# A change to a kernel

A Trainium2 kernel in raw Bass. Each change is traced through the code before it is run; then its result is given, and at the end why.

## The inputs

From the reference program:

~~~python
kernel_name = 'mk_gnn_resnorm_d2_gnn_r32_619fd0'
~~~

The reference program's inputs, by name, type and shape:

~~~text
x: float32 [3125, 128]
src: int32 [100000]
dst: int32 [100000]
edge_weight: float32 [100000]
L0_gnn_Wm: float32 [257, 128]
L0_gnn_bm: float32 [128]
L0_gnn_W1: float32 [256, 128]
L0_gnn_b1: float32 [128]
L0_gnn_W2: float32 [128, 128]
L0_gnn_b2: float32 [128]
L1_gnn_W1l: float32 [256, 128]
L1_gnn_b1l: float32 [256]
L1_gnn_W1r: float32 [256, 128]
L1_gnn_W2l: float32 [128, 256]
L1_gnn_b2l: float32 [128]
L1_gnn_W2r: float32 [128, 256]
~~~

## The kernel

This version passes the check below. Parts that the changes do not touch are left out, as marked.

~~~python
import concourse.bass as bass
from concourse import mybir
from contextlib import ExitStack
P = 128
N = 3125
F = 128
HID2 = 256
E = 100000
NT = -(-N // P)
LASTN = N - (NT - 1) * P
SB = 256
NS = -(-E // SB)
LASTE = E - (NS - 1) * SB
NG = -(-NS // 2)
BB = -(-NS // P)
BLAST = NS - (BB - 1) * P
EW = 2 * NG * SB
W = 13
COLS = NT * W
AW = N + W
AWORDS = NT * AW // 2
HR = 4
GR = 4
MR = 2
WR = 2
RC = 16
XG = 4
NX = -(-NT // XG)
NODST = 4095
BIG = 1.7e38
EPS = 1e-5
SLACK = 32
NBL = -(-N // 512)
LATE = NT - 3
ORDER = (5, 0, 1, 2, 3, 4, 6)
STARTS = "a superbatch's first destination node, which is below N"
def size(t):
    return LASTN if t == NT - 1 else P
# ... lines 39 to 53 stand in the diff
    for j in range(5):
# ... lines 55 to 61 stand in the diff
    return len(supers(g)) * SB
def gnn_kernel(nc, x, src, dst, w, Wm, bm, W1, b1, W2, b2, W1lT, b1l, W1rT, W2lT, b2l, W2rT, out):
    f32, i32, bf16, f16 = mybir.dt.float32, mybir.dt.int32, mybir.dt.bfloat16, mybir.dt.float16
    ALU, ACT = mybir.AluOpType, mybir.ActivationFunctionType
    def dram(name, shape, dt=f32):
        return nc.dram_tensor(name, shape, dt, kind="Internal").ap()
    zs_d = dram("zs_d", [NT * P, F])
    x1_d = dram("x1_d", [NT * P, F])
    r_d = dram("r_d", [NT * P, F])
    g_d = dram("g_d", [NT * P, F])
    parts_d = dram("parts_d", [NT * P, 3 * F], bf16)
    zr_d = dram("zr_d", [2 * P, NT * P])
    scale_d = dram("scale_d", [1, NT * P])
    mask_d = dram("mask_d", [1, EW + SB], bf16)
    wp_d = dram("wp_d", [3, EW], bf16)
    ww_d = dram("ww_d", [3, F], bf16)
    run_d = dram("run_d", [EW, F])
    ctx = ExitStack()
    with ctx:
        def sb(name, shape, dt=f32):
            return ctx.enter_context(nc.sbuf_tensor(name, shape, dt))
        def sem(name):
            return ctx.enter_context(nc.semaphore(name))
        def carve(base, *shapes):
            at, views = 0, []
            for dt, *dims in shapes:
# ... lines 88 to 105 left out
            assert at <= base.shape[1], (at, base.shape)
            return views
        ident = sb("ident", [P, P])
        ones_b = sb("ones_b", [P, P], bf16)
        one_r = sb("one_r", [1, 1])
        eps = sb("eps", [P, 1])
        scale_c = sb("scale_c", [P, NT])
        large = sb("large", [P, 1], i32)
        cols = sb("cols", [P, 5])
        b2_c = sb("b2_c", [P, F])
        ww9 = sb("ww9", [P, F], bf16)
        w1a, w1b, wc, w2 = (sb(n, [P, F]) for n in ("w1a", "w1b", "wc", "w2"))
        w1r = sb("w1r", [P, HID2])
        st = sb("st", [P, 2, 6])
        mv = sb("mv", [P, 2, 2])
        sd = sb("sd", [P, 2])
        rs = sb("rs", [P, 2])
        bm_c, b1_c, c0_c, b1l_c = cols[:, 0:1], cols[:, 1:2], cols[:, 2:3], cols[:, 3:5]
        adj_w = sb("adj_w", [P, AWORDS])
        adj = adj_w[:, :].bitcast(bf16).rearrange("p (h n) -> p h n", n=AW)
        (xin, xT, zs_s, dst_i, src_i, w_s, dst_f, src_f, hi_i, hi_f, lo_f, rel, key_f, ends_f, key3_f, key2_f, res,
         wp_s, mask_s, io_i, num_i, num_f, dn_i, dn_f, bad, over, ws, wd, wdT, ww_row, ww_res, ww_p, none_s) = carve(
            adj_w,
            (f32, NT, F), (f32, NT * P), (f32, NT, F),
            (i32, BB, SB), (i32, BB, SB), (f32, BB, SB), (f32, BB, SB), (f32, BB, SB), (i32, BB, SB), (f32, BB, SB),
            (f32, BB, SB), (f32, BB, SB), (f32, BB, SB), (f32, BB, SB), (f32, BB, SB), (f32, BB, P), (f32, BB, SB),
# ... lines 132 to 138 stand in the diff
            area,
            (f32, AW), (f32, F), (f32, P), (bf16, P), (f32, P), (f32, P), (bf16, 3, F), (f32, 2, P), (f32, P), (bf16, WR, 512),
# ... lines 141 to 147 stand in the diff
        (_, x1g, gres, b2b, _, w1l, w2_0, gparts, late, w2_1, scT, zrT, hB) = carve(
            area,
            (f32, AW), (f32, 2, 2, F), (f32, 2, F), (f32, F), (f32, 384 - F), (f32, HID2), (f32, HID2),
            (bf16, NT, 3 * F), (bf16, NT - 20, 3 * F), (f32, HID2), (f32, 512), (f32, 2, 512), (f32, 2, 2, 512))
        w2lr = (w2_0, w2_1)
        def part(h):
            return gparts[:, h, :] if h < 20 else late[:, h - 20, :]
        xr_last = gparts[:, NT - 1, :].bitcast(f32)[:, 0:F]
        def x_rows(t):
            return xr_last if t == NT - 1 else xr
        hT_last = gparts[:, NT - 2, :].bitcast(f32)[:, 0:F]
        def hid(t):
            return hT_last if t == NT - 1 else hT
        rx, yv, yo = carve(area, (f32, 3, F), (f32, 3, F), (f32, 3, F))
        (q_idx, q_mask, q_wp, q_on, q_rows, q_S, q_carry, q_out, node_i, node, q_dst_i, q_dst, q_junk, q_acc, q_cnt, q_has, q_scl,
         q_end, q_e, q_x, q_xT, q_a, q_aT, q_h, q_y, q_o, q_r, q_wd, q_w1l, q_w2l, q_w2r, q_bm, q_b2l, q_one) = carve(
            adj_w,
            (i32, 2), (bf16, SB), (bf16, SB), (f32, SB), (f32, 2, F), (f32, SB), (f32, 1), (f32, 2, P), (i32, NT), (f32, NT),
            (i32, SB), (f32, SB), (f32, 2 * NT, SB), (f32, 2, NT), (f32, 2, NT), (f32, NT), (f32, NT),
            (i32, NT), (f32, F), (f32, F), (f32, P), (f32, F), (f32, P), (f32, 2, P), (f32, F), (f32, F), (f32, F),
            (f32, F), (f32, HID2), (f32, 2, F), (f32, 2, F), (f32, F), (f32, F), (f32, P))
        bank = [ctx.enter_context(nc.psum_tensor(f"bank{i}", [P, 512], f32)) for i in range(8)]
        T_BANK, S_BANK, L_BANK, A_BANK, M0, M1 = bank[0:2], bank[2], bank[3], bank[4:6], bank[6], bank[7]
        clean, consts, order = sem("clean"), sem("consts"), sem("order")
        l_x = [sem(f"l_x{i}") for i in range(4)]
        l_src, l_dst, l_w, l_next, l_starts, l_ws, l_par, l_ww = (
# ... lines 174 to 184 left out
        l_mask = [sem(f"l_mask{i}") for i in range(MR)]
        l_wp = [sem(f"l_wp{i}") for i in range(WR)]
        l_quad, piece_ps, acc_sb = sem("l_quad"), sem("piece_ps"), sem("acc_sb")
        t_ps, scanned, sT_ps, st_sb = sem("t_ps"), sem("scanned"), sem("sT_ps"), sem("st_sb")
        made, picked, ae_ps, ae_sb = sem("made"), sem("picked"), sem("ae_ps"), sem("ae_sb")
        l_xr, xr_sb, deg_ps, scale_sb, scale_st = (
            sem(n) for n in ("l_xr", "xr_sb", "deg_ps", "scale_sb", "scale_st"))
        v_ps, hid_sb, o_ps, y_sb, var_sb, sd_sb = (sem(n) for n in ("v_ps", "hid_sb", "o_ps", "y_sb", "var_sb", "sd_sb"))
# ... lines 193 to 203 left out
        q_begin, q_noded, q_noted, q_in = sem("q_begin"), sem("q_noded"), sem("q_noted"), [sem(f"q_in{q}") for q in range(3)]
        q_counted, q_tile = sem("q_counted"), [sem(f"q_tile{q}") for q in range(3)]
        q_got = [sem(f"q_got{q}") for q in range(3)]
        q_ends = [sem(f"q_ends{q}") for q in range(3)]
        q_pe, q_act, q_dve = sem("q_pe"), sem("q_act"), sem("q_dve")
        block = ctx.enter_context(nc.Block())
        IN, LANDED = 96, 32
        PE_RUN, ACT_RUN, DVE_RUN = 2 * NS, NS, 3 * NS + 1
        PE_TILE, ACT_TILE, DVE_TILE = (5, 3, 0), (4, 2, 1), (7, 2, 5)
        DVE_COUNT = 3 * NS + 5
        def pe_at(q):
            return q * PE_RUN + NT * sum(PE_TILE[:q])
        def act_at(q):
            return q * ACT_RUN + NT * sum(ACT_TILE[:q])
        def dve_at(q):
            return 1 + q * DVE_RUN + NT * sum(DVE_TILE[:q]) + (DVE_COUNT if q else 0)
        def by_shape(eng, usual, general):
            eng.wait_ge(large_ready, 1)
            is_large = eng.value_load(large[0:1, 0:1], min_val=0, max_val=P)
            with eng.If(is_large):
                general()
            with eng.Else():
                usual()
        def tiled(table, t, m):
            return table[t * P:(t + m) * P, :].rearrange("(t p) f -> p t f", p=P)
        def slots(k, off):
# ... lines 230 to 236 stand in the diff
        def pieces(k, off=0):
            return [(c, *p) for c, p in enumerate(PIECES) if p[0] + off == k]
        def width(j):
            return min(512, N - 512 * j)
        @block.sync
        def _(sp):
            for i in range(3):
                sp.dma_start(xin[:, 8 * i:8 * i + 8, :], tiled(x, 8 * i, 8)).then_inc(l_x[i], 16)
            sp.dma_start(xin[0:LASTN, NT - 1, :], x[(NT - 1) * P:N, :]).then_inc(l_x[3], 16)
            sp.dma_start(ws[:, :], Wm[F:2 * F, :]).then_inc(l_ws, 16)
            sp.dma_start(ww_row[0:1, :], Wm[2 * F:2 * F + 1, :]).then_inc(l_ww, 16)
            for tile, table in ((wd[:, :], Wm[0:F, :]), (w1a[:, :], W1[0:F, :]), (w1b[:, :], W1[F:2 * F, :]), (w2[:, :], W2),
                                (w1r[:, :], W1rT), (bm_c, bm.rearrange("(p o) -> p o", o=1)),
                                (b1_c, b1.rearrange("(p o) -> p o", o=1)), (b1l_c[:, 0:1], b1l[0:P].rearrange("(p o) -> p o", o=1)),
                                (b1l_c[:, 1:2], b1l[P:HID2].rearrange("(p o) -> p o", o=1)),
                                (b2_c[:, :], b2.rearrange("(o f) -> o f", o=1).broadcast_to([P, F]))):
                sp.dma_start(tile, table).then_inc(l_par, 16)
            sp.wait_ge(ww_ready, 1)
            sp.dma_start(ww_d.rearrange("a f -> (a f)").rearrange("(o n) -> o n", o=1),
                         ww_p[0:1, :, :].rearrange("p a f -> p (a f)")).then_inc(ww_stored, 16)
            def store_rows(j):
                t, m = XG * j, min(XG, NT - XG * j)
                sp.wait_ge(zs_sb, j + 1)
                if size(t) == P:
                    sp.dma_start(tiled(zs_d, t, m), zs_s[:, t:t + m, :]).then_inc(zs_st, 16)
                else:
# ... lines 263 to 292 left out
            def usual():
                def load_edges(g):
                    n, i = edges(g), g % MR
                    if g >= MR:
                        sp.wait_ge(scanned, g - MR + 1)
                    sp.dma_start(mask[:, i, 0:n], mask_d[0:1, 512 * g:512 * g + n].broadcast_to([P, n])).then_inc(l_mask[i], 16)
# ... lines 299 to 325 left out
                for k in range(NG + 5):
                    if k < NG:
# ... lines 328 to 340 left out
                sp.wait_ge(picked, NG)
                sp.wait_ge(t_ps, NG)
# ... lines 343 to 345 left out
                sp.wait_ge(ae_ps, NS)
# ... lines 347 to 477 left out
        def _(act):
# ... lines 479 to 495 left out
            nc.scalar.copy(src_f[:, :, :], src_i[:, :, :]).then_inc(src_f_ready, 1)
            act.wait_ge(l_dst, 48)
            nc.scalar.copy(dst_f[:, :, :], dst_i[:, :, :]).then_inc(dst_f_ready, 1)
            def copy_xT(j):
                a, b = 512 * j, min(512 * j + 512, N)
                act.wait_ge(x_T, j + 1)
                nc.scalar.copy(xT[:, a:b], bank[2 + j % 2][:, 0:b - a]).then_inc(x_sb, 1)
# ... lines 503 to 505 left out
            nc.scalar.copy(wp_s[:, 0, :, :], w_s[:, :, :]).then_inc(w_high, 1)
# ... lines 507 to 509 left out
            nc.scalar.copy(wp_s[:, 1, :, :], res[:, :, :]).then_inc(w_mid, 1)
            for j in range(4, NX):
                copy_xT(j)
            for n, (u, tile) in enumerate(((0, lo_n), (1, lo_n), (0, key_n), (1, key_n), (0, key3_n), (1, key3_n))):
                act.wait_ge(nat_T, n + 1)
                nc.scalar.copy(tile[:, u, 0:NS], bank[(6, 7, 0, 1)[n % 4]][:, 0:NS]).then_inc(nat_sb, 1)
            act.wait_ge(nat_T, 7)
            nc.scalar.copy(key2_n[:, 0:NS], bank[0][:, 0:NS]).then_inc(nat_sb, 1)
            act.wait_ge(wd_T, 1)
            nc.scalar.copy(wdT[:, :], bank[5][:, 0:P]).then_inc(wd_sb, 1)
            act.wait_ge(l_starts, 32)
            act.wait_ge(zs_st, 16 * NX)
            act.wait_ge(wp_st, 16 * 3 * BB)
            act.wait_ge(mask_st, 16 * (BB + 1))
            act.wait_ge(large_ready, 1)
            act.wait_ge(wc_sb, 1)
            def usual():
                starts = []
                def adjacent(g):
                    for s in supers(g):
                        if s % RC == 0:
                            starts[:] = nc.values_load_multi_w_load_instructions(
                                d0_r[:, s:min(s + RC, NS)], engines=[mybir.EngineType.Activation], min_val=0, max_val=N - 1,
                                skip_runtime_bounds_check_because=STARTS)[1]
                        at = starts[s % RC]
                        act.wait_ge(ae_ps, s + 1)
                        if s:
                            act.wait_ge(ae_sb, s)
                        nc.scalar.copy(adj[:, :, bass.ds(at, W)], A_BANK[s % 2][:, 0:COLS].rearrange("p (h w) -> p h w", w=W))
                        nc.scalar.copy(aggT[:, bass.ds(at, W)], A_BANK[s % 2][:, 384:384 + W]).then_inc(ae_sb, 1)
# ... lines 540 to 548 stand in the diff
                def root(t):
                    act.wait_ge(var_sb, t + 1)
                    nc.scalar.activation(sd[0:size(t), 0:1], mv[0:size(t), 0, 1:2], ACT.Sqrt, bias=eps[0:size(t), :]).then_inc(sd_sb, 1)
                def copy_x1T(t):
                    act.wait_ge(x1_T, t + 1)
                    if t:
                        act.wait_ge(zr_st, 16 * t)
                    nc.scalar.copy(zr[:, 0, 0:size(t)], M0[:, 384:384 + size(t)]).then_inc(x1T_sb, 1)
                def copy_zr(t):
                    act.wait_ge(zr_ps, t + 1)
                    for a in range(2):
                        last = nc.scalar.activation(zr[:, a, 0:size(t)], M1[:, (2 + a) * P:(2 + a) * P + size(t)], ACT.Identity, bias=b1l_c[:, a:a + 1])
# ... lines 561 to 569 stand in the diff
                        copy_x1T(t)
                    for t in tiles(k, 9):
                        root(t)
                    for t in tiles(k, 4):
                        copy_xr(t)
                def relu(i):
                    j = ORDER[i]
                    act.wait_ge(h1_pre, i + 1)
                    nc.scalar.activation(hB[:, i % 2, :, 0:width(j)], hB[:, i % 2, :, 0:width(j)], ACT.Relu).then_inc(h1_sb, 1)
                def of_pair(n, i):
                    t, m = PAIRS[n]
                    return gparts[0:size(t), t:t + m, i * F:(i + 1) * F]
                def split(n):
                    t, m = PAIRS[n]
                    k = size(t)
                    act.wait_ge(gr_ps, n + 1)
                    nc.scalar.copy(of_pair(n, 0), bank[5 + n % 3][0:k, 0:m * HID2].rearrange("p (t f) -> p t f", f=HID2)[:, :, 0:F]).then_inc(g_high, 1)
                    act.wait_ge(g_rest, n + 1)
                    nc.scalar.copy(of_pair(n, 1), gres[0:k, 0:m, :]).then_inc(g_mid, 1)
                for j in range(NBL + 1):
                    if j < NBL:
                        relu(j)
                    for n in pairs_of(j - 1):
                        split(n)
                for t in range(NT):
                    act.wait_ge(z_var, t + 1)
                    nc.scalar.activation(sd[0:size(t), t % 2:t % 2 + 1], mv[0:size(t), t % 2, 1:2], ACT.Sqrt,
                                         bias=eps[0:size(t), :]).then_inc(z_sd, 1)
            def general():
                def run(q, i):
                    act.wait_ge(q_pe, i * 2 + (pe_at(q) + 2))
                    nc.scalar.copy(q_out[:, :, :], bank[1][:, 0:SB].rearrange("p (u f) -> p u f", f=F)).then_inc(q_act, 1)
# ... lines 602 to 609 left out
                for t in range(NT):
                    k, at = size(t), pe_at(0) + PE_RUN + 5 * t
                    act.wait_ge(q_pe, at + 1)
                    nc.scalar.copy(q_xT[:, 0:k], bank[0][:, 0:k]).then_inc(q_act, 1)
                    act.wait_ge(q_pe, at + 3)
                    nc.scalar.copy(q_aT[:, 0:k], bank[2][:, 0:k]).then_inc(q_act, 1)
# ... lines 616 to 620 left out
                for t in range(NT):
                    k, at = size(t), pe_at(1) + PE_RUN + 3 * t
                    act.wait_ge(q_pe, at + 1)
                    nc.scalar.copy(q_xT[:, 0:k], bank[0][:, 0:k])
                    nc.scalar.copy(q_aT[:, 0:k], bank[2][:, 0:k]).then_inc(q_act, 1)
# ... lines 626 to 636 left out
        def _(pool):
# ... lines 638 to 640 left out
            nc.gpsimd.affine_select(out=ident[:, :], in_=ident[:, :], compare_op=ALU.not_equal, fill=1.0, base=0,
# ... lines 642 to 653 left out
            def usual():
                for g in range(GR, NG):
# ... lines 656 to 688 left out
        def _(dve):
# ... lines 690 to 698 left out
            nc.vector.memset(ident[:, :], 0.0).then_inc(clean, 1)
# ... lines 700 to 709 left out
            nc.vector.tensor_copy(i_rel[:, 0:W], io_i[:, 1:W + 1])
# ... lines 711 to 734 left out
            nc.vector.scalar_tensor_tensor(key_f[:, :, :], hi_f[:, :, :], float(W), rel[:, :, :], ALU.mult, ALU.add).then_inc(rows_ready[1], 1)
# ... lines 736 to 760 left out
            link(nc.vector.tensor_scalar(bad[:, 0, :], bad[:, 0, :], float(W - 1), None, ALU.is_gt))
            nc.vector.tensor_reduce(over[:, 0:1], bad[:, :, 0:BB - 1], mybir.AxisListType.XY, ALU.add)
            link(nc.vector.tensor_reduce(over[0:BLAST, 1:2], bad[0:BLAST, :, BB - 1:BB], mybir.AxisListType.XY, ALU.add))
            link(nc.vector.tensor_reduce(over[:, 3:4], over[:, 0:3], mybir.AxisListType.X, ALU.add))
            nc.vector.tensor_scalar(over[:, 3:4], over[:, 3:4], 1.0, None, ALU.min).then_inc(bad_ready, 1)
            dve.wait_ge(bad_ps, 1)
            nc.vector.tensor_copy(large[0:1, 0:1], bank[4][0:1, 0:1]).then_inc(large_ready, 1)
            dve.wait_ge(wc_ps, 1)
            nc.vector.tensor_copy(c0_c, bank[5][:, 256:257])
            nc.vector.tensor_copy(wc[:, :], bank[5][:, P:2 * P]).then_inc(wc_sb, 1)
            dve.wait_ge(nat_sb, 7)
            def usual():
                def one_hots(g):
                    for s in supers(g):
                        if s >= HR:
                            dve.wait_ge(ae_ps, s - HR + 2)
                        r = s % HR
                        for u in range(2):
                            nc.vector.tensor_scalar(hot_l[:, r, u, :], i_key[:, 0:P], lo_n[:, u, s:s + 1], None, ALU.is_equal)
                            nc.vector.tensor_scalar(hot_d[:, r, u, :], i_key[:, 0:COLS], key_n[:, u, s:s + 1], None, ALU.is_equal)
                        nc.vector.tensor_tensor(hot_x[:, r, 0:NT], i_hi[:, 0:NT], key2_n[:, s:s + 1].broadcast_to([P, NT]),
                                                ALU.is_equal).then_inc(made, 1)
                def pick(g):
                    if g >= 2:
                        dve.wait_ge(ae_ps, 2 * (g - 1))
                    lasts = key3_n[:, :, 2 * g:2 * g + 2].unsqueeze(3).broadcast_to([P, 2, 2, W])
                    near = i_rel[:, 0:W].unsqueeze(1).unsqueeze(1).broadcast_to([P, 2, 2, W])
                    nc.vector.tensor_tensor(sel[:, g % 2, :, :, :], near, lasts, ALU.is_equal).then_inc(picked, 1)
                def scan(g):
# ... lines 790 to 801 stand in the diff
                    dve.wait_ge(piece_ps, c + 1)
                    if c:
                        dve.wait_ge(acc_sb, c)
                    if first:
                        nc.vector.tensor_copy(acc, made_by[:, 0:n]).then_inc(acc_sb, 1)
                    else:
                        nc.vector.tensor_tensor(acc, made_by[:, 0:n], acc, ALU.add).then_inc(acc_sb, 1)
                def degrees(t):
                    k = size(t)
                    dve.wait_ge(xr_sb, t + 1)
                    if t:
                        dve.wait_ge(scale_st, 16 * t)
                    nc.vector.tensor_scalar(hasB[:, 0:k], M1[:, 0:k], 1.0, None, ALU.min)
                    link(nc.vector.tensor_scalar(scB[:, 0:k], M1[:, 0:k], 1.0, None, ALU.max))
                    nc.vector.reciprocal(scB[:, 0:k], scB[:, 0:k]).then_inc(scale_sb, 1)
                def hidden(t):
                    k = size(t)
                    dve.wait_ge(v_ps, t + 1)
                    if 0 < t < NT - 1:
                        dve.wait_ge(x1_st, 32 * t)
                    if t:
                        dve.wait_ge(x1_T, t)
                    h = tmp[:, 0:k]
                    link(nc.vector.scalar_tensor_tensor(h, M0[:, 0:k], c0_c, hasB[:, 0:k], ALU.add, ALU.mult))
                    link(nc.vector.tensor_tensor(h, h, M0[:, P:P + k], ALU.add))
                    nc.vector.tensor_scalar(hid(t)[:, 0:k], h, b1_c, 0.0, ALU.add, ALU.max).then_inc(hid_sb, 1)
                def stats(t):
                    k = size(t)
                    y = tmp[0:k, :]
                    dve.wait_ge(o_ps, t + 1)
                    nc.vector.tensor_copy(scale_c[0:k, t:t + 1], M0[0:k, 0:1])
                    nc.vector.tensor_tensor(y, M0[0:k, 2 * P:2 * P + F], x_rows(t)[0:k, :], ALU.add).then_inc(y_sb, 1)
                    dve.wait_ge(y_sb, t + 1)
                    link(nc.vector.tensor_tensor(y, y, b2_c[0:k, :], ALU.add))
                    link(nc.vector.bn_stats(st[0:k, 0, :], y))
                    nc.vector.bn_aggr(mv[0:k, 0, :], st[0:k, 0, :]).then_inc(var_sb, 1)
                def normed(t):
                    k = size(t)
                    dve.wait_ge(sd_sb, t + 1)
                    link(nc.vector.reciprocal(rs[0:k, 0:1], sd[0:k, 0:1]))
                    nc.vector.tensor_scalar(hid(t)[0:k, :], tmp[0:k, :], mv[0:k, 0, 0:1], rs[0:k, 0:1], ALU.subtract, ALU.mult).then_inc(x1_sb, 1)
                def three_parts(t):
                    k = size(t)
                    p, rest = (pt[0:k] if t < NT - 2 else part(t)[0:k, :].rearrange("p (a f) -> p a f", f=F)), tmp[0:k, :]
                    if t >= NT - 2:
                        dve.wait_ge(ae_ps, NS)
                    dve.wait_ge(x1_sb, t + 1)
                    link(nc.vector.tensor_copy(p[:, 0, :], hid(t)[0:k, :]))
                    link(nc.vector.tensor_tensor(rest, hid(t)[0:k, :], p[:, 0, :], ALU.subtract))
                    link(nc.vector.tensor_copy(p[:, 1, :], rest))
                    nc.vector.tensor_tensor(p[:, 2, :], rest, p[:, 1, :], ALU.subtract).then_inc(parts_sb, 1)
                for k in range(SLOTS):
                    if k < NG:
                        scan(k)
# ... lines 856 to 864 stand in the diff
                        normed(t)
                    for t in tiles(k, 8):
                        stats(t)
                    for t in tiles(k, 6):
# ... lines 869 to 877 stand in the diff
                    n = width(j)
                    dve.wait_ge(l1_ps, i + 1)
                    dve.wait_ge(l_sc, 16 * (i + 1))
                    dve.wait_ge(acc_sb, len(PIECES) + 2)
                    m = aggT[:, 512 * j:512 * j + n]
                    link(nc.vector.tensor_tensor(m, bank[i % 3][:, 0:n], m, ALU.add))
                    nc.vector.tensor_tensor(m, m, scT[:, 0:n], ALU.mult).then_inc(mean_sb, 1)
                def joined(i):
                    n = width(ORDER[i])
                    dve.wait_ge(h1_ps, i + 1)
                    dve.wait_ge(l_zr, 16 * (i + 1))
                    if i >= 2:
                        dve.wait_ge(gr_ps, pairs_of(i - 2)[-1] + 1)
                    dve.wait_ge(zr_ps, NT)
                    for a in range(2):
                        last = nc.vector.tensor_tensor(hB[:, i % 2, a, 0:n], bank[3 + a][:, 0:n], zrT[:, a, 0:n], ALU.add)
                    last.then_inc(h1_pre, 1)
                def split(n):
                    t, m = PAIRS[n]
                    k = size(t)
                    b = bank[5 + n % 3][0:k, 0:m * HID2].rearrange("p (t f) -> p t f", f=HID2)
                    a = x1g[0:k, n % 2, 0:m, :]
                    dve.wait_ge(l_x1[n % 2], 16 * (n // 2 + 1))
                    dve.wait_ge(g_high, n + 1)
                    if n:
                        dve.wait_ge(g_sb, n)
# ... lines 904 to 1043 left out
        def _(pe):
            pe.wait_ge(consts, 2)
            pe.wait_ge(src_f_ready, 1)
            for u in range(2):
                for c in range(BB):
                    last = nc.tensor.transpose(bank[u][:, c * P:(c + 1) * P], src_f[:, c, u * P:(u + 1) * P], ident[:, :])
            last.then_inc(src_T, 1)
            def x_transposed(j):
                if j >= 2:
                    pe.wait_ge(x_sb, j - 1)
                for t in range(XG * j, min(XG * j + XG, NT)):
                    k, o = size(t), t % XG * P
                    pe.wait_ge(l_x[t // 8], 16)
                    last = nc.tensor.transpose(bank[2 + j % 2][:, o:o + k], xin[0:k, t, :], ident[0:k, 0:k])
# ... lines 1058 to 1066 left out
            def natural(n, rows, u):
# ... lines 1068 to 1072 left out
                for c in range(BB):
                    last = nc.tensor.transpose(b[:, c * P:(c + 1) * P], rows[:, c, u * P:(u + 1) * P], ident[:, :])
# ... lines 1075 to 1093 left out
            pe.wait_ge(bad_ready, 1)
            nc.tensor.matmul(bank[4][0:1, 0:1], over[:, 3:4], over[:, 4:5], start=True, stop=True).then_inc(bad_ps, 1)
            pe.wait_ge(l_par, 16 * 10)
            nc.tensor.transpose(bank[5][:, 0:P], wd[:, :], ident[:, :]).then_inc(wd_T, 1)
            pe.wait_ge(wd_sb, 1)
            nc.tensor.matmul(bank[5][:, P:2 * P], wdT[:, :], w1b[:, :], start=True, stop=True)
            nc.tensor.matmul(bank[5][:, 2 * P:2 * P + 1], w1b[:, :], bm_c, start=True, stop=True).then_inc(wc_ps, 1)
            pe.wait_ge(nat_sb, 7)
            pe.wait_ge(wc_sb, 1)
            pe.wait_ge(large_ready, 1)
            pe.wait_ge(l_ww, 64)
            def usual():
                def rows_T(g):
                    n, o = edges(g), T_BANK[g % 2]
                    pe.wait_ge(l_wp[g % WR], 48 * (g // WR + 1))
                    if g >= 2:
                        pe.wait_ge(scanned, g - 1)
                    nc.tensor.matmul(o[:, 0:n], ww9[0:9, :], wp9[:, g % WR, 0:n], start=True, stop=False)
                    pe.wait_ge(landed[g % GR], 64 * (g // GR) + 16 * (n // P))
                    for b in range(n // P):
                        last = nc.tensor.matmul(o[:, b * P:(b + 1) * P], gring[:, g % GR * 4 + b, :], ident[:, :],
                                                start=False, stop=b == n // P - 1, is_transpose=True)
                    last.then_inc(t_ps, 1)
                def products(g):
                    n = edges(g)
                    pe.wait_ge(scanned, g + 1)
# ... lines 1120 to 1126 stand in the diff
                    pe.wait_ge(picked, g + 1)
                    for s in supers(g):
                        o, r, q = A_BANK[s % 2], s % HR, (s - 1) % HR
                        pe.wait_ge(made, s + 1)
                        if s >= 2:
# ... lines 1132 to 1138 stand in the diff
                                                    stop=u == 1 and s == 0)
                        if s:
                            last = nc.tensor.matmul(o[:, 0:COLS].rearrange("p (h w) -> p h w", w=W)[:, :, 0], hot_l[:, q, 1, :],
                                                    hot_x[:, q, 0:NT], start=False, stop=True)
                        last.then_inc(ae_ps, 1)
                def degrees(t):
                    k, c = size(t), t * P
                    pe.wait_ge(l_xr, 16 * (t + 1))
                    pe.wait_ge(ae_sb, supers(last_group(t))[-1] + 1)
                    if t:
                        pe.wait_ge(y_sb, t)
                    if t >= 2:
                        pe.wait_ge(zr_sb, t - 1)
                    for h in range(NT):
                        nc.tensor.matmul(M1[:, 0:k], ones_b[:, :], adj[:, h, c:c + k], start=h == 0, stop=h == NT - 1)
                    nc.tensor.transpose(M1[:, P:P + k], x_rows(t)[0:k, :], ident[0:k, 0:k]).then_inc(deg_ps, 1)
                def values(t):
                    k = size(t)
                    pe.wait_ge(xr_sb, t + 1)
                    nc.tensor.matmul(M0[:, 0:k], wc[:, :], xTt[:, 0:k], start=True, stop=True)
                    nc.tensor.matmul(M0[:, P:P + k], w1a[:, :], xTt[:, 0:k], start=True, stop=False)
                    nc.tensor.matmul(M0[:, P:P + k], w1b[:, :], aggT[:, t * P:t * P + k], start=False, stop=True).then_inc(v_ps, 1)
                def outputs(t):
                    k = size(t)
                    pe.wait_ge(hid_sb, t + 1)
                    nc.tensor.matmul(M0[0:k, 2 * P:2 * P + F], hid(t)[:, 0:k], w2[:, :], start=True, stop=True)
                    nc.tensor.matmul(M0[0:k, 0:1], scB[0:1, 0:k], one_r[0:1, 0:1], start=True, stop=True).then_inc(o_ps, 1)
                def x1_transposed(t):
                    k = size(t)
                    pe.wait_ge(x1_sb, t + 1)
                    nc.tensor.transpose(M0[:, 384:384 + k], hid(t)[0:k, :], ident[0:k, 0:k]).then_inc(x1_T, 1)
# ... lines 1170 to 1182 left out
                def half_piece(c, j, h0, h1, at, load):
                    if at == h0:
                        pe.wait_ge(l_quad, 16 * len([p for p in PIECES[:c + 1] if p[4]]))
                        pe.wait_ge(ae_sb, supers(last_group(4 * j + 3))[-1] + 1)
                        if c:
                            pe.wait_ge(acc_sb, c)
                    for h in (at, at + 1):
                        last = products_of(L_BANK, j, h, quad[:, h - h0, :], h == h0, h == h1 - 1)
                    if at + 2 == h1:
                        last.then_inc(piece_ps, 1)
                def drain_piece(j, h0, h1):
                    for h in range(h0, h1):
                        last = products_of(bank[0] if j == 5 else L_BANK, j, h, part(h), h == 0, h == LATE - 1)
                    if h1 == LATE:
                        last.then_inc(piece_ps, 1)
                def layer1(i, h0, h1):
                    if i >= 3:
                        pe.wait_ge(mean_sb, i - 2)
                    pe.wait_ge(parts_sb, h1)
                    for h in range(h0, h1):
                        last = products_of(bank[i % 3], ORDER[i], h, part(h), h == LATE, h == NT - 1)
                    if h1 == NT:
                        last.then_inc(l1_ps, 1)
                for k in range(SLOTS):
                    for c, _, j, h0, h1, load in pieces(k, 1):
                        if h1 - h0 == 4:
                            half_piece(c, j, h0, h1, h0 + 2, load)
                    for c, _, j, h0, h1, load in pieces(k):
                        half_piece(c, j, h0, h1, h0, load)
# ... lines 1212 to 1220 stand in the diff
                        x1_transposed(t)
                    for t in tiles(k, 7):
                        outputs(t)
                    for t in tiles(k, 5):
                        values(t)
                    for t in tiles(k, 3):
                        degrees(t)
                    for i, (at, j, h0, h1) in enumerate(DRAIN):
                        if at == k:
                            if i == 0:
                                pe.wait_ge(ae_sb, NS)
                            if i < 3:
                                pe.wait_ge(l_parts[i], 32 if i == 2 else 16)
                            if i == 3:
                                pe.wait_ge(acc_sb, len(PIECES))
                            drain_piece(j, h0, h1)
                            if i == 3:
                                pe.wait_ge(acc_sb, len(PIECES) + 1)
                                for n in range(3):
                                    layer1(n, LATE, NT - 1)
                for n in range(3):
                    layer1(n, NT - 1, NT)
                def hidden(i):
                    n = width(ORDER[i])
                    pe.wait_ge(l_tail, 80)
                    pe.wait_ge(mean_sb, i + 1)
# ... lines 1247 to 1265 left out
                for j in range(NBL + 1):
# ... lines 1267 to 1270 left out
                    if j + 3 < NBL:
                        layer1(j + 3, LATE, NT)
# ... lines 1273 to 1285 left out
            def general():
                def run(q, i):
# ... lines 1288 to 1290 left out
                    for u in range(2):
                        last = nc.tensor.matmul(bank[0][:, u * P:(u + 1) * P], q_rows[:, u, :], ident[:, :], start=q > 0, stop=q > 0 or u == 1)
                    last.then_inc(q_pe, 1)
                    pe.wait_ge(q_dve, i * 3 + (dve_at(q) + 1 + 2))
                    for u in range(2):
                        last = nc.tensor.transpose(bank[1][:, u * P:(u + 1) * P], q_S[:, u * P:(u + 1) * P], ident[:, :])
# ... lines 1297 to 1304 left out
                for t in range(NT):
                    k, at, act_now = size(t), dve_at(1) - NT * 7 + 7 * t, act_at(0) + ACT_RUN + 4 * t
                    pe.wait_ge(q_tile[0], 32 * t + 16)
                    nc.tensor.transpose(bank[0][:, 0:k], q_x[0:k, :], ident[0:k, 0:k]).then_inc(q_pe, 1)
# ... lines 1309 to 1312 left out
                    nc.tensor.transpose(bank[2][:, 0:k], q_a[0:k, :], ident[0:k, 0:k]).then_inc(q_pe, 1)
# ... lines 1314 to 1318 left out
                    nc.tensor.matmul(bank[4][0:k, 0:F], q_one[0:1, 0:k], b2_c[0:1, :], start=False, stop=True).then_inc(q_pe, 1)
                runs(1)
                for t in range(NT):
                    k, at, act_now = size(t), dve_at(2) - NT * 2 + 2 * t, act_at(1) + ACT_RUN + 2 * t
                    pe.wait_ge(q_dve, at + 1)
                    nc.tensor.transpose(bank[0][:, 0:k], q_x[0:k, :], ident[0:k, 0:k])
                    nc.tensor.transpose(bank[2][:, 0:k], q_a[0:k, :], ident[0:k, 0:k]).then_inc(q_pe, 1)
                    pe.wait_ge(q_act, act_now + 1)
                    for a in range(2):
                        o = bank[3][:, a * P:a * P + k]
                        nc.tensor.matmul(o, q_w1l[:, a * P:(a + 1) * P], q_aT[:, 0:k], start=True, stop=False)
                        last = nc.tensor.matmul(o, w1r[:, a * P:(a + 1) * P], q_xT[:, 0:k], start=False, stop=True)
                    last.then_inc(q_pe, 1)
                    pe.wait_ge(q_act, act_now + 2)
                    for o, wt in ((bank[4][0:k, 0:F], q_w2l), (bank[4][0:k, F:2 * F], q_w2r)):
                        for a in range(2):
                            last = nc.tensor.matmul(o, q_h[:, a, 0:k], wt[:, a, :], start=a == 0, stop=a == 1 and wt is q_w2l)
                    last = nc.tensor.matmul(bank[4][0:k, F:2 * F], q_one[0:1, 0:k], q_b2l[0:1, :], start=False, stop=True)
                    last.then_inc(q_pe, 1)
                runs(2)
            by_shape(pe, usual, general)
_INS = ["x", "src", "dst", "edge_weight", "L0_gnn_Wm", "L0_gnn_bm", "L0_gnn_W1", "L0_gnn_b1", "L0_gnn_W2", "L0_gnn_b2",
        "L1_gnn_W1l", "L1_gnn_b1l", "L1_gnn_W1r", "L1_gnn_W2l", "L1_gnn_b2l", "L1_gnn_W2r"]
_TRANSPOSED = ["L1_gnn_W1l", "L1_gnn_W1r", "L1_gnn_W2l", "L1_gnn_W2r"]
def kernel(**inputs):
    import numpy as np
# ... lines 1345 to 1351 stand in the diff
        a = np.ascontiguousarray(a.T if name in _TRANSPOSED else a)
        arrays[f"in_{name}_dram"] = a
        args.append(nc.dram_tensor(f"in_{name}_dram", a.shape, _mybir.dt.from_np(a.dtype), kind="ExternalInput").ap())
    args.append(nc.dram_tensor("out_0_dram", (N, F), _mybir.dt.float32, kind="ExternalOutput").ap())
    gnn_kernel(nc, *args)
    r = run(nc, [arrays], core_ids=[0])
    return r.results[0]["out_0_dram"]
~~~

## The check

Each version is built for the chip and then run in the instruction-level simulator with its race detector on. The run must end, and the outputs must be finite and agree with the reference within bounds. A version can fail by a data race, a semaphore race, a deadlock, NaN or inf, wrong values, a read of memory that it has not written, or a refusal by the build. The simulator fills memory that was never written with NaN and refuses most reads of bytes that still belong to an earlier tile.

## Change 1, to the kernel above

~~~diff
--- before.py
+++ after.py
@@ -39,15 +39,15 @@
 def last_group(t):
     return min(NG - 1, 8 * t + 9)
 def turn(t):
-    return NG + 5 if t == NT - 1 else last_group(t)
+    return NG + 6 if t == NT - 1 else last_group(t) + 1
 def plan():
     made = []
     for p in range(5):
-        s = 32 * p + 38
+        s = 32 * p + 39
         for q in range(p):
             made.append((s, p, 4 * q, 4 * q + 4, True))
             s += 3
-        s = max(s, 32 * p + 49)
+        s = max(s, 32 * p + 50)
         for j in range(p + 1):
             made.append((s, j, 4 * p, 4 * p + 4, j == 0))
             s += 2
@@ -55,7 +55,7 @@
         made.append((NG - 3 + j, j, 20, LATE, j == 0))
     return made
 PIECES = plan()
-DRAIN = ((NG + 4, 5, 0, 8), (NG + 8, 5, 8, 16), (NG + 10, 5, 16, LATE), (NG + 12, 6, 0, LATE))
+DRAIN = ((NG + 5, 5, 0, 8), (NG + 9, 5, 8, 16), (NG + 11, 5, 16, LATE), (NG + 13, 6, 0, LATE))
 def supers(g):
     return range(2 * g, min(2 * g + 2, NS))
 def edges(g):
@@ -132,7 +132,7 @@
             (bf16, 3, BB, SB), (bf16, BB, SB),
             (i32, 512), (i32, BB), (f32, BB), (i32, BB), (f32, BB), (f32, 4, BB), (f32, 5), (f32, F), (f32, F), (f32, F),
             (f32, F), (f32, F), (bf16, 3, F), (bf16, 2))
-        AREA = 14752
+        AREA = 15776
         area = sb("area", [P, AREA])
         (aggT, xr, xTt, hasB, tmp, hT, pt, zr, scB, edge,
          src_n, lo_n, key_n, key3_n, key2_n, gring, hot_l, hot_d, hot_x, S, St, mask, sel, i_key, i_hi, i_rel, quad) = carve(
@@ -141,7 +141,7 @@
             (i32, 2, NS), (f32, 2, NS), (f32, 2, NS), (bf16, 2, 2 * NG), (bf16, NS + 1),
             (f32, GR * 4, F),
             (bf16, HR, 2, P), (bf16, HR, 2, COLS), (bf16, HR, NT + 1),
-            (f32, 2, 512), (f32, 512), (bf16, MR, 512), (f32, 2, 2, 2, W),
+            (f32, 3, 512), (f32, 2, 512), (bf16, MR, 512), (f32, 2, 2, 2, W),
             (f16, COLS + 1), (bf16, NT + 1), (bf16, W + 1), (bf16, 4, 3 * F))
         wp9 = edge[0:9]
         d0_r = edge[64:65].bitcast(i32).rearrange("p a b -> p (a b)")
@@ -230,7 +230,7 @@
             return k - off if 0 <= k - off < NG else None
         def tiles(k, off):
             return [t for t in range(NT) if turn(t) + off == k]
-        SLOTS = NG + 5 + 17
+        SLOTS = NG + 6 + 17
         PAIRS = [(t, min(2, NT - t)) for j in ORDER for t in range(4 * j, min(4 * j + 4, NT), 2)]
         def pairs_of(i):
             return [n for n, (t, m) in enumerate(PAIRS) if i >= 0 and t // 4 == ORDER[i]]
@@ -540,9 +540,9 @@
                 def messages(g):
                     n = edges(g)
                     act.wait_ge(sT_ps, g + 1)
-                    if g:
-                        act.wait_ge(ae_ps, 2 * g)
-                    nc.scalar.copy(St[:, 0:n], S_BANK[:, 0:n]).then_inc(st_sb, 1)
+                    if g >= 2:
+                        act.wait_ge(ae_ps, 2 * (g - 1))
+                    nc.scalar.copy(St[:, g % 2, 0:n], S_BANK[:, 0:n]).then_inc(st_sb, 1)
                 def copy_xr(t):
                     act.wait_ge(deg_ps, t + 1)
                     nc.scalar.copy(xTt[:, 0:size(t)], M1[:, P:P + size(t)]).then_inc(xr_sb, 1)
@@ -561,9 +561,9 @@
                     last.then_inc(zr_sb, 1)
                 for k in range(SLOTS):
                     if slots(k, 2) is not None:
-                        adjacent(k - 2)
-                    if slots(k, 1) is not None:
-                        messages(k - 1)
+                        messages(k - 2)
+                    if slots(k, 3) is not None:
+                        adjacent(k - 3)
                     for t in tiles(k, 15):
                         copy_zr(t)
                     for t in tiles(k, 12):
@@ -790,12 +790,12 @@
                     n = edges(g)
                     dve.wait_ge(t_ps, g + 1)
                     dve.wait_ge(l_mask[g % MR], 16 * (g // MR + 1))
-                    if g >= 2:
-                        dve.wait_ge(sT_ps, g - 1)
+                    if g >= 3:
+                        dve.wait_ge(sT_ps, g - 2)
                     if g:
                         dve.wait_ge(scanned, g)
-                    nc.vector.tensor_tensor_scan(S[:, g % 2, 0:n], mask[:, g % MR, 0:n], T_BANK[g % 2][:, 0:n],
-                                                 S[:, (g + 1) % 2, 511:512] if g else 0.0, ALU.min, ALU.max).then_inc(scanned, 1)
+                    nc.vector.tensor_tensor_scan(S[:, g % 3, 0:n], mask[:, g % MR, 0:n], T_BANK[g % 2][:, 0:n],
+                                                 S[:, (g + 2) % 3, 511:512] if g else 0.0, ALU.min, ALU.max).then_inc(scanned, 1)
                 def add_piece(c, j, first):
                     n = width(j)
                     acc, made_by = aggT[:, 512 * j:512 * j + n], (bank[0] if j == 5 else L_BANK)
@@ -856,9 +856,9 @@
                     for c, s, j, h0, h1, _ in pieces(k, 1) + pieces(k):
                         if s + (h1 - h0) // 2 - 1 == k:
                             add_piece(c, j, h0 == 0)
-                    if slots(k, 1) is not None:
-                        one_hots(k - 1)
-                        pick(k - 1)
+                    if slots(k, 2) is not None:
+                        one_hots(k - 2)
+                        pick(k - 2)
                     for t in tiles(k, 11):
                         three_parts(t)
                     for t in tiles(k, 10):
@@ -869,9 +869,9 @@
                         hidden(t)
                     for t in tiles(k, 5):
                         degrees(t)
-                    if k == NG + 11:
+                    if k == NG + 12:
                         add_piece(len(PIECES), 5, True)
-                    if k == NG + 16:
+                    if k == NG + 17:
                         add_piece(len(PIECES) + 1, 6, True)
                 def mean(i):
                     j = ORDER[i]
@@ -1120,7 +1120,7 @@
                     if g:
                         pe.wait_ge(st_sb, g)
                     for b in range(n // P):
-                        last = nc.tensor.transpose(S_BANK[:, b * P:(b + 1) * P], S[:, g % 2, b * P:(b + 1) * P], ident[:, :])
+                        last = nc.tensor.transpose(S_BANK[:, b * P:(b + 1) * P], S[:, g % 3, b * P:(b + 1) * P], ident[:, :])
                     last.then_inc(sT_ps, 1)
                 def adjacent(g):
                     pe.wait_ge(st_sb, g + 1)
@@ -1132,7 +1132,7 @@
                             pe.wait_ge(ae_sb, s - 1)
                         for u in range(2):
                             b = s % 2 * 2 + u
-                            nc.tensor.matmul(o[:, 384:384 + W], St[:, b * P:(b + 1) * P], sel[:, g % 2, u, s % 2, :],
+                            nc.tensor.matmul(o[:, 384:384 + W], St[:, g % 2, b * P:(b + 1) * P], sel[:, g % 2, u, s % 2, :],
                                              start=u == 0, stop=u == 1)
                         for u in range(2):
                             last = nc.tensor.matmul(o[:, 0:COLS], hot_l[:, r, u, :], hot_d[:, r, u, :], start=u == 0,
@@ -1212,9 +1212,9 @@
                     if k < NG:
                         rows_T(k)
                     if slots(k, 2) is not None:
-                        adjacent(k - 2)
-                    if slots(k, 1) is not None:
-                        products(k - 1)
+                        products(k - 2)
+                    if slots(k, 3) is not None:
+                        adjacent(k - 3)
                     for t in tiles(k, 14):
                         roots(t)
                     for t in tiles(k, 11):
@@ -1345,7 +1345,7 @@
     import concourse.bacc as bacc
     from concourse import mybir as _mybir
     from concourse.bass_utils import run_bass_kernel_spmd as run
-    nc = bacc.Bacc("TRN2", target_bir_lowering=False, num_devices=1, dynamic_dma_scratch_size=8192)
+    nc = bacc.Bacc("TRN2", target_bir_lowering=False, num_devices=1, dynamic_dma_scratch_size=4096)
     arrays, args = {}, []
     for name in _INS:
         a = np.asarray(inputs[name])
~~~

### Trace

1. The hunks in order.
- `turn`, `plan`, `DRAIN`: tile, piece and drain slots move one later. The last family `(NG - 3 + j, j, 20, LATE, ...)` stays.
- `AREA` goes 14752 to 15776. S becomes `(f32, 3, 512)` and St becomes `(f32, 2, 512)`. `SLOTS` gains one.
- ACT: `messages` writes `St[:, g % 2]` under a looser `ae_ps` wait. It runs at k-2, `adjacent` at k-3.
- DVE: `scan` uses `S[:, g % 3]` under a looser `sT_ps` wait, with carry from `(g + 2) % 3`. `one_hots` and `pick` run at k-2. The two late `add_piece` slots gain one.
- PE: `products` reads S % 3 at k-2, `adjacent` reads St % 2 at k-3.
- Builder: DMA scratch 8192 to 4096.

2. Constants: NT=25, LASTN=53, NS=391, NG=196, COLS=325, AW=3138, AWORDS=39225, LATE=22.

3. Does SBUF still hold it? In bytes per partition: adj_w 156900 and area 63104 make 220004. The small tensors are ident 512, ones_b 256, one_r 4, eps 4, scale_c 100, large 4, cols 20, b2_c 512, ww9 256, four weights 2048, w1r 1024, st 48, mv 16, sd 8, rs 8, together 4820. The total is 224824. The Trainium skill gives 224 KiB active per partition, 229376; less 4096 of scratch that is 225280, leaving 456. Rounding each tensor to 32 bytes would add 232, still inside. Area grew 4096 bytes and the scratch shrank 4096.

4. Does the carve fit 15776 words? Word offsets: xr 3138, edge 4290, src_n 4802, lo_n 5584, key_n 6366, key3_n 7148, key2_n 7540, gring 7736, hot_l 9784, hot_d 10296, hot_x 11596, S 11648, St 13184, mask 14208, sel 14720, i_key 14824, i_hi 14987, i_rel 15000, quad 15007, end 15775. It fits.

5. The second carve keeps its places: gparts 4802 to 9602, late to 10562, w2_1 to 10818, scT to 11330, zrT to 12354, hB to 14402. Everything before S is unmoved, so gparts and late overlay what they did. zrT covers S[0] and part of S[1], as before. hB now lies over S[1]'s tail, S[2], St and the start of mask. DVE writes hB only after `h1_ps`, which PE raises after every `adjacent`. PE has by then waited on `st_sb` and `scanned`, and DVE raises `scanned` on the scans that read mask.

6. S ring. `scan(g)` overwrites the buffer of g-3 and waits `sT_ps >= g - 2`, which is products(0..g-3). At g=3 it waits 1: products(0) has read S[0]. At g=100: S[1], wait 98, products(97), and 97%3=1. At g=195: S[0], wait 193, products(192). The carry reads (g+2)%3 = (g-1)%3, column 511, behind `scanned >= g`. Groups 0 to 194 are all 512 wide, so column 511 is written; only group 195 has 256. At g=0 the carry is 0.0.

7. St ring. `messages(g)` overwrites group g-2 and waits `ae_ps >= 2 * (g - 1)`, supers 0 to 2g-3, all of group g-2. At g=2 that is 2, group 0. PE's `adjacent(g)` reads St[g%2] after `st_sb >= g + 1`. S_BANK remains single: `products(g)` waits `st_sb >= g`, so ACT has drained g-1 before PE writes, and ACT waits `sT_ps >= g + 1`. No bank collision.

8. The other rings. hot_* has four slots: `one_hots` at s waits `ae_ps >= s - 2`, so index s-3 is finished, the last reader of slot s-4 through `q=(s-1)%HR`. sel: `pick(g)` waits group g-2. A_BANK: PE waits `ae_sb >= s - 1`, super s-2 drained. T_BANK: `rows_T(g)` waits `scanned >= g - 1`, scan(g-2).

9. Can the new order deadlock? Take slot k=100.
- PE: rows_T(100) needs scanned 99 (DVE slot 98). products(98) needs scanned 99 and st_sb 98 (messages(97), ACT slot 99). adjacent(97) needs st_sb 98, picked 98 and made 195 and 196 (DVE slot 99), and ae_sb 193 and 194 (adjacent(96), ACT slot 99).
- ACT: messages(98) needs sT_ps 99 (PE slot 100) and ae_ps 194 (group 96, PE slot 99). adjacent(97) needs ae_ps 195 and 196, PE slot 100.
- DVE: scan(100) needs t_ps 101, PE's first work in slot 100, and sT_ps 98, products(97), PE slot 99. one_hots(98), s=196 and 197, needs ae_ps 194 and 195, the second being super 194, PE slot 100. That adjacent(97) needs nothing from DVE slot 100.

Every edge goes to an earlier slot or an earlier place in the same slot. At the start, slots 0 to 2 have none of the k-3 work. At the end, products(195) falls in slot 197 and adjacent(195) in slot 198.

10. Tiles. Degrees of tile t falls in slot last_group+4 and waits `ae_sb` through last_group, produced in ACT slot last_group+3. Tile 24: turn 202, degrees 205, copy_zr 217, below SLOTS=219. Tile 23: turn 194, three_parts 205, which waits `ae_ps >= NS` (slot 198).

11. Pieces. p=1 starts at 71; tile 7 has turn 66 and values in PE slot 71. The first add_piece over block 1 is in DVE slot 72, behind `piece_ps` raised in PE slot 72, after values(7). The p=4 run goes 167 to 176, then 179 to 187, its last second half at 188, below 193. Could the fixed last family be too early? Rows 20 and 21: three_parts(21) at 178+11=189, four slots before 193 where there were five. The quad load that must follow their store is in left-out sync lines.

12. Drain. Bank 0 is reused at slot 201 after `ae_sb >= NS` (slot 198), by when scan(194) has read it. The drain steps at 201, 205 and 207 end with piece_ps; DVE adds at 208. Step 209 waits `acc_sb` of len(PIECES), then +1 (slot 208), then layer1 with parts_sb 24 (slot 205). The add for block 6 is in DVE slot 213, after values(24) at 207. All resolvable.

13. Does sync's unchanged `for k in range(NG + 5):` cut off a shifted tile? Its loop ends at k=200, then it waits picked, t_ps and ae_ps, met in slots 197, 195 and 198. Whether a tile store formerly at 200 (such as offset 15, tile 22) now falls outside depends on left-out lines, as does whatever follows the loop. No printed line shows a loss.

14. Is 4096 bytes of scratch enough for the Pool gathers? By 16-byte descriptors that is 256 per ring partition. Sixteen gathers in flight (4 groups of 4, from `64 * (g // GR)`), at about 9 descriptors per engine, need 144. The gather lines are left out. The Trainium skill warns that overfilling the carveout hangs, but this estimate is below it.

15. Weighing. Ring depths, waits, offsets and bytes all agree, and the slot order is acyclic. The riskiest new access is scan's write of `S[:, g % 3]` ahead of PE's transpose, closed by `dve.wait_ge(sT_ps, g - 2)`. What remains is the unseen sync code and the smaller scratch. The forecast is a pass.

Verdict before the run: it passes the check (chance of passing: 79 in 100).

### Result

The version passed the check. It also gave the right result on a Trainium2 chip.

## Why change 1 passed

A near version failed with a data race:

~~~text
RaceCondition: Single-core race (core 0)
READ(area) without proper synchronization with prior op WRITE(area) which is DVE instruction #1009, but this READ is only synchronized with DVE instructions through #1007.
Prior Instruction I-15147 : DVE TensorCopy wait:S[acc_sb]>=1 out=[dt.float32@area_set+512:[[15776, 128], [1, 512]]] in=[dt.float32@bank3_set:[[512, 128], [1, 512]]]  update:S[acc_sb]++1
Current Instruction I-22251 :  PE Matmult out=[dt.float32@bank6_set+128:[[512, 128], [1, 128]]] in=[dt.float32@area_set+896:[[15776, 128], [1, 128]], dt.float32@w1b_set:[[128, 128], [1, 128]]] start_tensor_calc=False stop_tensor_calc=True tile_size=(128, 128) tile_position=(0, 0)  update:S[v_ps]++1
~~~

From that version to this one:

~~~diff
--- before.py
+++ after.py
@@ -44,9 +44,9 @@
     made = []
     for p in range(5):
-        s = 32 * p + 38
+        s = 32 * p + 39
         for q in range(p):
             made.append((s, p, 4 * q, 4 * q + 4, True))
             s += 3
-        s = max(s, 32 * p + 49)
+        s = max(s, 32 * p + 50)
         for j in range(p + 1):
             made.append((s, j, 4 * p, 4 * p + 4, j == 0))
~~~

The easiest break was between the pieces and `values`. `add_piece` overwrites a block of `aggT` that `values` reads. For block 1, `hidden` and `stats` do not order that overwrite. Its order comes from PE issue order plus `dve.wait_ge(piece_ps, c + 1)`.

With the new `turn`, tile 7 has turn 66 and `values(7)` runs in PE slot 71. `s = 32 * p + 39` puts the first piece of block 1 in slot 71 and its second half, which raises `piece_ps`, in slot 72. The semaphore therefore follows the read; the Trainium skill's TensorE page says matmuls start and complete in program order.

The near version kept `s = 32 * p + 38`. The second half then ran in slot 71, where the loop issues pieces before `values`. `piece_ps` rose first, and DVE could overwrite block 1 while `values(7)` had still to read it.

The message names this pair. The TensorCopy with `S[acc_sb]>=1` writes area+512 for 512 words from bank3, which is piece c=1. The Matmult with `w1b` reads area+896, which is tile 7, and is synchronized only through #1007, not #1009. The companion `32 * p + 50` moves the later pieces with the tiles; no run shows it alone.

The trace in hindsight. The forecast was right. Step 11 decided it: piece at 71, `values(7)` at 71, add at 72 "behind piece_ps raised in PE slot 72, after values(7)". That is exactly the order the near version lost.

Recounted: 224824 bytes with 456 left, the carve end at 15775, the ring waits at groups 3, 100 and 195, the slot-100 edges, and drain slots 201 to 209. 

Steps 13 and 14, and the quad load in step 11, rested on left-out sync and gather lines; 144 descriptors was an estimate. For this program, the pass and the chip result settle the doubts about a hang from the smaller scratch and about tiles lost from the sync loop.

To carry over. When a change delays the stage that reads a buffer, recompute the slot of every later overwriter of that buffer, and, where the reading engine itself raises the semaphore releasing the overwrite (as PE does with `piece_ps` here), check that it is raised after the read in that engine's own order, including order within one slot.
